# A change to a kernel

A Trainium2 kernel in raw Bass. Each change is traced through the code before it is run; then its result is given, and at the end why.

## The inputs

From the reference program:

~~~python
kernel_name = 'mk_gnn_ffn_d2_gnn_r8_8fb75c'
~~~

The reference program's inputs, by name, type and shape:

~~~text
x: float32 [1250, 512]
src: int32 [20000]
dst: int32 [20000]
edge_weight: float32 [20000]
L0_gnn_eps: float32 []
L0_gnn_W1: float32 [512, 1024]
L0_gnn_b1: float32 [1024]
L0_gnn_g1: float32 [1024]
L0_gnn_be1: float32 [1024]
L0_gnn_W2: float32 [1024, 512]
L0_gnn_b2: float32 [512]
L0_gnn_g2: float32 [512]
L0_gnn_be2: float32 [512]
L0_ffn_gate_w: float32 [1, 512, 8]
L0_ffn_experts: float32 [8, 512, 512]
L1_gnn_weight: float32 [512, 512]
L1_ffn_rw: float32 [7, 512]
L1_ffn_rb: float32 [7]
L1_ffn_w1: float32 [8, 512, 2048]
L1_ffn_b1: float32 [8, 2048]
L1_ffn_w2: float32 [8, 2048, 512]
L1_ffn_b2: float32 [8, 512]
~~~

## The kernel

This version passes the check below. Parts that the changes do not touch are left out, as marked.

~~~python
from contextlib import ExitStack
import numpy as np
import concourse.bass as bass
from concourse import mybir
F32 = mybir.dt.float32
F32R = mybir.dt.float32r
F16 = mybir.dt.float16
BF16 = mybir.dt.bfloat16
I32 = mybir.dt.int32
ACT = mybir.ActivationFunctionType
ALU = mybir.AluOpType
X = mybir.AxisListType.X
N = 1250
D = 512
TR = 125
NT = N // TR
# ... lines 17 to 27 left out
SLOTS = 2
# ... lines 29 to 37 left out
NE = 8
TOP = N // NE
PLACES = 160
NP = NE * PLACES
CH = PLACES // 2
NG = NP // 128
# ... lines 44 to 55 left out
DG_TOP, DG_STEP, DG_FIRST, DG_END = 0, 8, 16, 18
# ... lines 57 to 62 left out
C_SEL = C_W2K + NW
C_Q = C_SEL + 2 * SLOTS
C_G = C_Q + 128
C_TOKEN = C_G + NG
C_END = C_TOKEN + 2 * NT
def shape_constants():
# ... lines 69 to 83 left out
    c[:, C_SEL:C_Q] = (2 * p[:, None, None] + np.arange(2)[:, None] - np.arange(SLOTS)).reshape(128, 2 * SLOTS)
# ... lines 85 to 89 left out
    c[:, C_Q:C_G] = np.arange(128)
    c[:, C_G:C_TOKEN] = np.arange(NG)
    token = TR * np.arange(NT)[None] + p[:, None]
    c[:, C_TOKEN:] = np.stack([token // 128 * 128, token % 128], 2).reshape(128, 2 * NT)
    digits = np.zeros((128, DG_END), np.float32)
    tried = np.zeros((128, len(SHIFTS) + 1), np.float32)
    for r, s in enumerate(SHIFTS):
# ... lines 97 to 99 left out
        digits[:, DG_TOP + r] = np.where(used, TOP, 2 * N)
    for r in range(len(SHIFTS)):
        digits[:, DG_STEP + r] = (0 if r == HIGH - 1 else tried[:, r + 1]) - tried[:, r]
    digits[:, DG_FIRST] = tried[:, 0]
    digits[:, DG_FIRST + 1] = tried[:, HIGH]
    return c, digits
# ... lines 106 to 124 left out
class Steps:
    def __init__(self, semaphore):
        self.engine, self.semaphore, self.n = None, semaphore, 0
    def on(self, engine):
        self.engine = engine
        return self
    def mark(self, ins):
        ins.then_inc(self.semaphore, 1)
        self.n += 1
        return self.n
    def wait(self, n=None):
        self.engine.wait_ge(self.semaphore, self.n if n is None else n)
    def then(self, ins):
        n = self.mark(ins)
        self.wait()
        return n
# ... lines 141 to 145 left out
def phase_adjacency(nc, sem, g):
    RING = 3
    LOAD = 5
    room = Room(nc, g.scratch_at)
# ... lines 150 to 169 left out
    room = Room(nc, CUT_END)
# ... lines 171 to 177 left out
    at = Record()
# ... lines 179 to 208 left out
    later_loads = [
        (g.digits[:, :], g.bits_d), (g.eps0[:, :], g.gnn0_eps.partition_broadcast(128)),
# ... lines 211 to 247 left out
    with nc.Block() as block:
        @block.sync
        def _(sp):
# ... lines 251 to 253 left out
            sp.dma_start(g.edge_consts[:, :], g.consts_d[:, C_COL:C_Q]).then_inc(tables_loaded, 16)
# ... lines 255 to 262 left out
        def _(v):
            s = g.steps.on(v)
# ... lines 265 to 268 left out
            s.then(v.tensor_scalar(win_i[:, :], raw_i[:, 1, :], float(WIN_MUL), 0.0, ALU.mult, ALU.add))
# ... lines 270 to 278 left out
            s.then(v.tensor_scalar(scaled_i[:, :], raw_i[:, 0, :], float(SRC_MUL), float(16 << SRC_SHIFT),
                                   ALU.mult, ALU.add))
            s.then(v.tensor_single_scalar(high_i[:, :], scaled_i[:, :], SRC_SHIFT, ALU.logical_shift_right))
            s.mark(v.scalar_tensor_tensor(out=keylow[:, 1, :], in0=high_i[:, :], scalar=-float(TR),
                                          in1=raw_i[:, 0, :], op0=ALU.mult, op1=ALU.add))
            s.then(v.scalar_tensor_tensor(out=part_key[:, :], in0=win_i[:, :], scalar=float(KEY - WIN),
                                          in1=raw_i[:, 1, :], op0=ALU.mult, op1=ALU.add))
            at.keyed = s.mark(v.scalar_tensor_tensor(out=keylow[:, 0, :], in0=high_i[:, :], scalar=float(WIN),
# ... lines 287 to 290 left out
            s.then(v.tensor_scalar(meets1[:, :], ext[:, 0], g.rowno[0:NW, :], None, ALU.is_le))
# ... lines 292 to 299 left out
            s.then(v.tensor_scalar(lohi[:, 0:1], ends[:, 0:1], 256.0, float(NB - 1), ALU.add, ALU.min))
            at.diag = s.mark(v.tensor_scalar(diag[:, :], g.ident[0:NW, 0:NW], lohi[:, 0:1], None, ALU.mult))
            at.span = s.mark(v.scalar_tensor_tensor(out=span[:, :], in0=lohi[:, 1:2], scalar=-float(SLOTS),
# ... lines 303 to 305 left out
            at.chosen = s.mark(v.tensor_tensor(
                chosen[:, :, :, :].rearrange("q h u w -> q (h u) w"),
                g.psum[0:EQ, 2, 0:NW].unsqueeze(1).to_broadcast(shape),
                g.slot_at[0:EQ, :].unsqueeze(2).to_broadcast(shape), ALU.is_equal))
# ... lines 310 to 316 left out
            m, need = v.alloc_register("more_made_blocks"), v.alloc_register("more_used_needed")
# ... lines 318 to 323 left out
            for n in range(NSETS):
# ... lines 325 to 331 left out
                v.tensor_tensor(L[:, n % RING, 0:pairs], g.lows[0:EB, :].unsqueeze(1).to_broadcast(shape),
                                g.pair_low[:, windows, :].rearrange("p w u -> p (w u)").unsqueeze(2).to_broadcast(shape),
                                ALU.is_equal).then_inc(low_made, 1)
                if n == 0:
                    v.wait_ge(turned, KEY_PICKED)
                    s.then(v.tensor_tensor(g.pair_key[:, :, :].rearrange("p w u -> p u w"),
                                           picked(PICK_KEY).rearrange("p (u w) -> p u w", u=SLOTS),
                                           g.w2k[0:EB, :].unsqueeze(1).to_broadcast([EB, SLOTS, NW]), ALU.subtract))
# ... lines 340 to 342 left out
                v.tensor_tensor(E[:, n % RING, 0:pairs], g.columns[0:EB, :].unsqueeze(1).to_broadcast(shape),
                                g.pair_key[:, windows, :].rearrange("p w u -> p (w u)").unsqueeze(2).to_broadcast(shape),
                                ALU.is_equal).then_inc(column_made, 1)
                v.reg_mov(need, m)
                with v.Fori(0, extra[n % LOAD]) as k:
                    lo = load_first(v, first, n)
                    v.wait_ge(more_used, v.snap(need))
                    for j in range(pairs // SLOTS):
                        b = lo[j] + k
                        v.tensor_scalar(L_more[:, n % 2, j, :], g.lows[0:EB, :],
                                        g.by_block[:, 1, bass.ds(b + SLOTS, 1)], None, ALU.is_equal)
                        ins = v.tensor_scalar(E_more[:, n % 2, j, :], g.columns[0:EB, :],
                                              float(KEY * (n * SET + j + 1)),
                                              g.by_block[:, 0, bass.ds(b + SLOTS, 1)], ALU.add, ALU.is_equal)
                    ins.then_inc(more_made, 1)
                    v.reg_add(m, m, 1)
                    v.reg_add(need, m, 1)
# ... lines 360 to 388 left out
        def _(t):
            t.sem_inc(more_used, 2)
            t.sem_inc(drained, 2 * RING)
            t.wait_ge(g.steps.semaphore, at.spread)
# ... lines 393 to 397 left out
            t.wait_ge(g.steps.semaphore, at.keyed)
# ... lines 399 to 405 left out
            t.wait_ge(g.steps.semaphore, at.diag)
            t.matmul(g.psum[0:EQ, 2, 0:NW], g.ones[0:NW, 0:EQ], diag[:, :],
                     start=True, stop=True).then_inc(turned, 1)
            t.wait_ge(g.steps.semaphore, at.span)
            t.transpose(g.psum[0:1, ROWS, 0:NW], lohi[:, 0:1], g.ident[0:NW, 0:NW])
            t.transpose(g.psum[0:1, ROWS, NW:2 * NW], span[:, :], g.ident[0:NW, 0:NW]).then_inc(turned, 1)
            t.wait_ge(g.steps.semaphore, at.chosen)
# ... lines 413 to 417 left out
            t.wait_ge(g.steps.semaphore, at.blocks)
# ... lines 419 to 421 left out
            for n in range(NSETS):
# ... lines 423 to 429 left out
                if n in TILE_SET:
                    i = TILE_SET[n]
                    if i == 0:
                        t.wait_ge(g.steps.semaphore, at.vecs)
# ... lines 434 to 492 left out
        def _(a):
# ... lines 494 to 501 left out
            a.wait_ge(g.steps.semaphore, at.blocks)
# ... lines 503 to 597 left out
def phase_gnn0(nc, sem, g):
# ... lines 599 to 601 left out
    at = A1_END + A0_BYTES
# ... lines 603 to 608 left out
    room = Room(nc, A1_END + 2 * COLS)
# ... lines 610 to 654 left out
    with nc.Block() as block:
# ... lines 656 to 669 left out
        def _(q):
# ... lines 671 to 674 left out
            q.tensor_tensor(g.gate_part[:, :, :], by_tile, g.rstd[:, :].unsqueeze(2).to_broadcast(shape),
                            ALU.mult).then_inc(gate_step, 1)
            q.tensor_tensor(g.gate_base[:, :, :], g.shift[:, :].unsqueeze(2).to_broadcast(shape),
                            gate_sum.unsqueeze(1).to_broadcast(shape), ALU.mult).then_inc(gate_step, 1)
# ... lines 679 to 810 left out
        def _(v):
            s = g.steps.on(v)
# ... lines 813 to 879 left out
            norm1(KH0 - 1)
            for i in range(2, len(order2)):
                cut2(i)
            for b, (lo, hi) in enumerate(BLOCKS):
                for d in range(KD):
                    v.wait_ge(m2_drained, KD * b + d + 1)
                    made = s.mark(v.bn_stats(bn.stats[:, d * 3 + b, :], g.yT[:, d, lo:hi]))
                    if b == 2 and d:
                        s.wait(made - 1 if d == 1 else made - 2)
                        s.mark(v.bn_aggr(bn.mv4[:, d - 1, :], bn.stats[:, 3 * d - 3:3 * d, :]))
            s.wait(made)
            s.then(v.bn_aggr(bn.mv4[:, KD - 1, :], bn.stats[:, 3 * KD - 3:3 * KD, :]))
            bn_scale_shift(v, s, g, m2_var, m2_dev, 1, bn.mv4[:, :, 0], bn.mv4[:, :, 1], g.b2v[:, :], g.g2v[:, :],
                           g.be2v[:, :], bn.scale[:, 0:KD], None,
                           [bn.a[:, 0:KD], bn.b[:, 0:KD], bn.c[:, 0:KD], bn.d[:, 0:KD]])
            v.tensor_tensor(bn.shift[:, 0:KD], bn.b[:, 0:KD], g.be2v[:, :], ALU.add).then_inc(m2_scaled, 1)
def turn_y(g):
    def produce(t, i, out):
        for d in range(KD):
            ins = t.transpose(out[:, d * 128:(d + 1) * 128], g.yT[:, d, i * TR:(i + 1) * TR], g.ident[:, :])
        return ins
    return produce
def project(g):
    def produce(t, i, out):
        c = slice(i * TR, (i + 1) * TR)
        for k in range(KD):
            ins = cut_products(t, out, (g.gthi[:, k, c], g.gtlo[:, k, c]),
                               (g.WThi[:, k, :], g.WTlo[:, k, :]), k == 0, k == KD - 1)
        return ins
    return produce
def turn_groups():
    return [(t, c, min(4, NT - c)) for t in range(NT) for c in range(t, NT, 4)]
TURNS = len(turn_groups())
TURNS_IN_ROWS = 3
TURNS_IN_SINKHORN = TURNS_IN_ROWS + SINKHORN - 1
assert TURNS == TURNS_IN_SINKHORN + len(SHIFTS)
def turn_bank(i):
    if i < TURNS_IN_ROWS:
        return 4
    return 2 * (i % 3) if i < TURNS_IN_SINKHORN else 5
def turn_tensor(t, g, turned, moved, i):
    r, c0, n = turn_groups()[i]
    if i >= TURNS_IN_SINKHORN or 1 <= i < TURNS_IN_ROWS:
        t.wait_ge(moved, 2 * i)
    elif i >= TURNS_IN_ROWS + 2:
        t.wait_ge(moved, 2 * (i - 2))
    for j in range(n):
        t.transpose(g.psum[0:TR, turn_bank(i), j * TR:(j + 1) * TR],
                    g.A1T[0:TR, c0 + j, r * TR:(r + 1) * TR], g.ident[0:TR, 0:TR])
        ins = t.transpose(g.psum[0:TR, turn_bank(i) + 1, j * TR:(j + 1) * TR],
                          g.A1T[0:TR, r, (c0 + j) * TR:(c0 + j + 1) * TR], g.ident[0:TR, 0:TR])
    ins.then_inc(turned, 1)
def turn_scalar(a, g, turned, moved, i):
    r, c0, n = turn_groups()[i]
    a.wait_ge(turned, i + 1)
    a.activation(g.A1T[0:TR, r, c0 * TR:(c0 + n) * TR], g.psum[0:TR, turn_bank(i), 0:n * TR],
                 ACT.Copy).then_inc(moved, 1)
    a.wait_ge(moved, 2 * i + 1)
    a.activation(g.A1T[0:TR, c0:c0 + n, r * TR:(r + 1) * TR],
                 g.psum[0:TR, turn_bank(i) + 1, 0:n * TR].rearrange("p (c w) -> p c w", c=n),
                 ACT.Copy).then_inc(moved, 1)
def phase_route(nc, sem, g, produce, rows):
    room = Room(nc, g.route_at)
    P16 = room("plan_sixteen_times", [TR, NT, NE, 16], F32)
    above_c = room("above_candidate", [128, N], F32)
    assert room.next <= g.route_end
    room = Room(nc, g.route_at2)
    gates = room("gates", [TR, NT, NE], F32)
    gate_shift = room("gate_shift", [TR, NT, NE], F32)
    tables = room("place_tables", [128, C_END - C_Q], F32)
    tables16 = room("place_tables_bf16", [128, C_TOKEN - C_Q], BF16)
    hot_place = room("place_onehot", [TR, NT, 128], BF16)
    hot_group = room("group_onehot", [TR, NT, NG], BF16)
    token_part = room("token_by_group", [TR, NT, NG, 2], BF16)
    token = room("token_of_place_f32", [128, NG], F32)
    place_i = room("place_i", [TR, NT], I32)
    digits_i = room("place_digits_i", [TR, 2, NT], I32)
    digits = room("place_digits", [TR, 2, NT], BF16)
    plan = room("plan", [TR, NT, NE], F32)
    rank, chosen = (room(name, [TR, NE, NT], F32) for name in ("rank", "chosen"))
# ... lines 960 to 965 stand in the diff
    rcol = small("rcol", [TR, NE], F32)
    rowsum = small("rowsum", [TR, NT], F32)
    rrow = small("rrow", [TR, NT], F32)
    bits = small("threshold_bits", [128, 1], I32)
    low_bits = small("threshold_low_bits", [128, 1], I32)
    cand = small("candidate_bits", [128, 1], I32)
    count = small("count", [128, 1], F32)
    enough = small("enough", [128, 1], BF16)
    diag = small("threshold_diag", [128, NE], F32)
    need = small("need", [TR, NE], F32)
    place = small("place", [TR, NT], F32)
    is_out = small("is_out", [TR, NT], F32)
    at = Record()
    at.tried = [None] * len(SHIFTS)
    FIRST_COLUMNS = ((0, TR), (TR, BLOCKS[0][1]))
    ROWS_BEFORE_TURN = (5, 7, 9)
    produced = sem("c_produced")
    added = sem("c_added")
    stats = g.norm.next_rows()
    normed = sem("c_normed")
    to_sum = sem("r_to_sum")
    moved = sem("r_moved")
    to_count = sem("r_to_count")
    counted = sem("r_counted")
    back = sem("r_back")
    applied = sem("r_applied")
    turned_a = sem("r_turned_a")
# ... lines 993 to 998 stand in the diff
    by_expert = plan[:, :, :].rearrange("p t e -> p e t")
    def flat(ap):
        return ap.rearrange("p e t -> p (e t)")
    def make_bf16(v, s):
        for to, of in ((ident16, g.ident), (ones16, g.ones), (blk16, g.blk16)):
            s.mark(v.tensor_copy(to[:, :], of))
        s.mark(v.tensor_tensor(upto16[:, :], g.upto, g.ones, ALU.subtract))
        at.steps_made = s.mark(v.tensor_copy(step16[:, :], g.digits[:, DG_STEP:DG_END]))
    with nc.Block() as block:
        @block.vector
        def _(v):
            s = g.steps.on(v)
            at.applied = []
            for lo, hi in FIRST_COLUMNS:
                for d in range(KD // 2, KD):
                    at.scaled = s.mark(v.tensor_scalar(g.yT[:, d, lo:hi], g.yT[:, d, lo:hi], g.bn.scale[:, d:d + 1],
                                                       g.bn.shift[:, d:d + 1], ALU.mult, ALU.add))
                for d in range(KD // 2, KD):
                    s.wait(at.scaled - (KD - 1 - d))
                    last = s.mark(v.tensor_scalar(g.yT[:, d, lo:hi], g.yT[:, d, lo:hi], 0.0, None, ALU.max))
                at.applied.append(last)
            stat = []
            for i in range(NT):
                v.wait_ge(produced, i + 1)
                v.tensor_tensor(g.x_rows[:, i, :], g.x_rows[:, i, :], g.psum[0:TR, i % 4, :],
                                ALU.add).then_inc(added, 1)
                if i:
                    s.wait(stat[i - 1])
                    v.bn_aggr(g.meanvar[:, i - 1, :], g.stats[:, i - 1, :]).then_inc(stats.var, 1)
                v.wait_ge(added, i + 1)
                stat.append(s.mark(v.bn_stats(g.stats[:, i, :], g.x_rows[:, i, :])))
            def inverse(lo, hi):
                v.wait_ge(stats.dev, stats.after(hi - 1))
                v.reciprocal(g.rstd[:, lo:hi], g.dev[:, lo:hi]).then_inc(stats.inverse, hi - lo)
            def row_shift(lo, hi):
                v.wait_ge(stats.inverse, stats.after(hi - 1))
                v.scalar_tensor_tensor(out=g.shift[:, lo:hi], in0=g.meanvar[:, lo:hi, 0], scalar=-1.0,
                                       in1=g.rstd[:, lo:hi], op0=ALU.mult, op1=ALU.mult).then_inc(stats.ready, hi - lo)
            gate_sum = g.x_gates[:, NT * NE:(NT + 1) * NE]
            E = NT - 1
            early = [TR, E, NE]
            inverse(0, E)
            s.wait(stat[E])
            v.bn_aggr(g.meanvar[:, E, :], g.stats[:, E, :]).then_inc(stats.var, 1)
            row_shift(0, E)
            v.wait_ge(moved, 1)
            s.then(v.tensor_tensor(gates[:, :, :], g.gate_base[:, :, :],
                                   g.psum[0:TR, 7, 0:NT * NE].rearrange("p (t e) -> p t e", t=NT), ALU.add))
            at.scaled_gates = s.mark(v.tensor_tensor(
                gates[:, 0:E, :], gates[:, 0:E, :], g.rstd[:, 0:E].unsqueeze(2).to_broadcast(early), ALU.mult))
            v.wait_ge(stats.ready, stats.after(E - 1))
            at.shifts = s.mark(v.tensor_tensor(gate_shift[:, 0:E, :], g.shift[:, 0:E].unsqueeze(2).to_broadcast(early),
                                               gate_sum.unsqueeze(1).to_broadcast(early), ALU.mult))
            inverse(E, NT)
            s.wait(at.shifts)
            s.mark(v.tensor_tensor(gates[:, 0:E, :], gates[:, 0:E, :], gate_shift[:, 0:E, :], ALU.add))
            row_shift(E, NT)
            at.scaled_gates = s.mark(v.tensor_scalar(gates[:, E, :], gates[:, E, :], g.rstd[:, E:NT], None, ALU.mult))
            v.wait_ge(stats.ready, stats.after(E))
            s.wait(at.scaled_gates)
            s.then(v.scalar_tensor_tensor(out=gates[:, E, :], in0=gate_sum, scalar=g.shift[:, E:NT],
                                          in1=gates[:, E, :], op0=ALU.mult, op1=ALU.add))
            def cut_rest(e, i):
                half = slice(i % 2 * 256, (i % 2 + 1) * 256)
                v.wait_ge(w_hi, KD * e + i // 2 + 1)
                v.tensor_tensor((g.ewlo0, g.ewlo1)[e][:, i // 2, half], g.eraw[:, e, i // 2, half],
                                (g.ewhi0, g.ewhi1)[e][:, i // 2, half].bitcast(F32), ALU.subtract).then_inc(w_lo, 1)
            s.then(v.tensor_scalar(plan[:, :, :], gates[:, :, :], FLOOR, None, ALU.max))
            for i in range(SINKHORN):
                v.tensor_reduce(colsum[:, :], by_expert, X, ALU.add).then_inc(to_sum, 1)
                cut_rest(0, i)
                v.wait_ge(moved, i + 2)
                s.then(v.reciprocal(rcol[:, :], g.psum[0:TR, 6, 0:NE]))
                s.then(v.tensor_tensor(plan[:, :, :], plan[:, :, :], rcol[:, :].unsqueeze(1).to_broadcast([TR, NT, NE]),
                                       ALU.mult))
                s.then(v.tensor_reduce(rowsum[:, :], plan[:, :, :], X, ALU.add))
                s.then(v.reciprocal(rrow[:, :], rowsum[:, :]))
                s.then(v.tensor_tensor(plan[:, :, :], plan[:, :, :], rrow[:, :].unsqueeze(2).to_broadcast([TR, NT, NE]),
                                       ALU.mult))
            at.planned = []
            for lo in (0, NT // 2):
                at.planned.append(s.mark(v.tensor_copy(
                    P16[:, lo:lo + NT // 2, :, :],
                    plan[:, lo:lo + NT // 2, :].unsqueeze(3).to_broadcast([TR, NT // 2, NE, 16]))))
            make_bf16(v, s)
            v.wait_ge(moved, SINKHORN + 2)
            for r, shift in enumerate(SHIFTS):
                if r:
                    v.wait_ge(counted, r)
                if r < HIGH:
                    at.tried[r] = s.then(v.tensor_copy(cand[:, :], g.psum[:, 7, 16:17]))
                else:
                    if r == HIGH:
                        s.mark(v.tensor_copy(bits[:, :], g.psum[:, 7, 16:17]))
                    at.tried[r] = s.then(v.tensor_copy(low_bits[:, :], g.psum[:, 7, 17:18]))
                    s.then(v.tensor_tensor(cand[:, :], bits[:, :], low_bits[:, :], ALU.bitwise_or))
                s.then(v.tensor_scalar(above_c[:, :].rearrange("p (b c) -> p b c", b=5), V, cand[:, :].bitcast(F32),
                                       0.0, ALU.is_ge, ALU.add, accum_out=count[:, :]))
                v.tensor_scalar(enough[:, :], count[:, :], g.digits[:, DG_TOP + r:DG_TOP + r + 1], float(2**shift),
                                ALU.is_ge, ALU.mult).then_inc(to_count, 1)
                cut_rest(1, r)
            v.wait_ge(counted, len(SHIFTS))
            s.then(v.tensor_copy(low_bits[:, :], g.psum[:, 7, 17:18]))
            s.then(v.tensor_tensor(bits[:, :], bits[:, :], low_bits[:, :], ALU.bitwise_or))
# ... lines 1103 to 1109 stand in the diff
                                   X, ALU.add))
# ... lines 1111 to 1153 stand in the diff
        @block.tensor
        def _(t):
            def gate_products(i):
                for d in range(KD):
                    ins = t.matmul(g.psum[0:TR, 7, i * NE:(i + 1) * NE], g.yT[:, d, i * TR:(i + 1) * TR],
                                   g.gate[:, d, :], start=d == 0, stop=d == KD - 1)
                return ins
            for i in range(NT):
                if i < 2:
                    t.wait_ge(g.steps.semaphore, at.applied[i])
                    t.wait_ge(applied, KD // 2 * (i + 1))
                elif i in (3, 6):
                    t.wait_ge(applied, KD + KD * (i // 3))
                if i >= 4:
                    t.wait_ge(added, i - 3)
                produce(t, i, g.psum[0:TR, i % 4, :]).then_inc(produced, 1)
                ins = gate_products(i)
                if i in ROWS_BEFORE_TURN:
                    turn_tensor(t, g, turned_a, moved_a, ROWS_BEFORE_TURN.index(i))
            ins.then_inc(moved, 1)
            t.wait_ge(added, NT)
            for i in range(SINKHORN):
                t.wait_ge(to_sum, i + 1)
                t.matmul(g.psum[0:TR, 6, 0:NE], g.ones[0:TR, 0:TR], colsum[:, :], start=True,
                         stop=True).then_inc(moved, 1)
                if i < SINKHORN - 1:
                    turn_tensor(t, g, turned_a, moved_a, TURNS_IN_ROWS + i)
            t.wait_ge(moved_a, 2 * TURNS_IN_SINKHORN)
            for i in range(NT):
                if i in (0, NT // 2):
                    t.wait_ge(g.steps.semaphore, at.planned[i // (NT // 2)])
                if i == NT - 2:
                    t.wait_ge(g.steps.semaphore, at.steps_made)
                    for c in range(2):
                        t.matmul(g.psum[:, 7, 16 + c:17 + c], ident16[:, :],
                                 step16[:, DG_FIRST - DG_STEP + c:DG_FIRST - DG_STEP + c + 1], start=c == 0,
                                 stop=False, skip_group_check=True)
                ins = t.transpose(g.psum[:, i // 2, i % 2 * TR:(i % 2 + 1) * TR],
                                  P16[:, i, :, :].rearrange("p e c -> p (e c)"), g.ident[0:TR, 0:TR])
            ins.then_inc(moved, 1)
            for r in range(len(SHIFTS)):
                column = g.psum[:, 7, 16:17] if r < HIGH else g.psum[:, 7, 17:18]
                t.wait_ge(g.steps.semaphore, at.tried[r])
                t.matmul(column, ident16[:, :], step16[:, r:r + 1], start=False, stop=False, skip_group_check=True)
                turn_tensor(t, g, turned_a, moved_a, TURNS_IN_SINKHORN + r)
                t.wait_ge(to_count, r + 1)
                t.matmul(column, blk16[:, :], enough[:, :], start=False, stop=True,
                         skip_group_check=True).then_inc(counted, 1)
            def over_tokens(bank, weights, of):
                return t.matmul(g.psum[0:TR, bank, 0:NE * NT], weights[0:TR, 0:TR], flat(of[:, :, :]), start=True,
# ... lines 1204 to 1219 stand in the diff
        @block.scalar
        def _(a):
            def apply(columns, d):
                lo, hi = columns
                a.activation(g.yT[:, d, lo:hi], g.yT[:, d, lo:hi], ACT.Relu, bias=g.bn.shift[:, d:d + 1],
                             scale=g.bn.scale[:, d:d + 1]).then_inc(applied, 1)
            def deviations(lo, hi):
                a.wait_ge(stats.var, stats.after(hi - 1))
                a.activation(g.dev[:, lo:hi], g.meanvar[:, lo:hi, 1], ACT.Sqrt,
                             bias=g.eps_col[0:TR, :]).then_inc(stats.dev, hi - lo)
            def store_rows(t):
                a.wait_ge(stats.ready, stats.after(t))
                norm_rows(a, g, rows, t).then_inc(normed, 1)
            def cut_w(e, k):
                a.wait_ge(g.w_loaded[e], 16)
                a.activation((g.ewhi0, g.ewhi1)[e][:, k, :], g.eraw[:, e, k, :], ACT.Copy).then_inc(w_hi, 1)
            for columns in FIRST_COLUMNS:
                for d in range(KD // 2):
                    apply(columns, d)
            for columns in BLOCKS[1:]:
                for d in range(KD):
                    apply(columns, d)
            for i in range(TURNS_IN_ROWS):
                turn_scalar(a, g, turned_a, moved_a, i)
                if i < 2:
                    cut_w(0, i)
            deviations(0, NT - 1)
            deviations(NT - 1, NT)
            for i in range(SINKHORN - 1):
                turn_scalar(a, g, turned_a, moved_a, TURNS_IN_ROWS + i)
                if i < 2 * KD - 2:
                    cut_w((i + 2) // KD, (i + 2) % KD)
            for t in range(3):
                store_rows(t)
            for r in range(len(SHIFTS)):
                turn_scalar(a, g, turned_a, moved_a, TURNS_IN_SINKHORN + r)
                if 3 + r < NT:
                    store_rows(3 + r)
        @block.gpsimd
# ... lines 1259 to 1264 stand in the diff
                sp.dma_start(g.eraw[:, e], g.experts[e].rearrange("(k p) d -> p k d", p=128)).then_inc(
                    g.w_loaded[e], 16)
            sp.dma_start(tables[:, :], g.consts_d[:, C_Q:C_END]).then_inc(tables_in, 16)
            for e, of in ((0, range(3)), (1, range(3, NT))):
                for t in of:
                    sp.wait_ge(normed, t + 1)
                    sp.dma_start(g.c_d[t * TR:(t + 1) * TR, :], g.c_rows[:, t, :]).then_inc(g.c_stored, 16)
                sp.wait_ge(w_lo, len(SHIFTS) * (e + 1))
                sp.dma_start(g.eraw[:, e], g.experts[e + 2].rearrange("(k p) d -> p k d", p=128)).then_inc(
                    g.w_loaded[e], 16)
class Gather1:
    RING = 3
    EARLY = 3
    def __init__(self, sem, g):
        self.g = g
        self.hi_cut = sem("g1_hi")
        self.lo_cut = sem("g1_lo")
        self.used = sem("g1_used")
        self.summed = sem("g1_summed")
        self.t_hi = sem("g1_thi")
        self.t_lo = sem("g1_tlo")
        both = [(b, k) for k in range(NT - 2) for b in range(2)]
        self.order = both + [(b, k) for b in range(2) for k in (NT - 2, NT - 1)] + [(2, k) for k in range(NT)]
    def chunks_behind(self, k):
        return range(2 * k + 1, 2 * k + 3) if k >= 1 else ()
    def scalar_chunk(self, a, i):
        g, (b, k) = self.g, self.order[i]
        lo, hi = BLOCKS[b]
        if i >= self.RING:
            a.wait_ge(self.used, i - self.RING + 1)
        a.activation(g.a1hi[:, i % self.RING, 0:hi - lo], g.A1T[0:TR, k, lo:hi], ACT.Copy).then_inc(self.hi_cut, 1)
    def scalar_drain(self, a, b):
        g, (lo, hi) = self.g, BLOCKS[b]
        a.wait_ge(self.summed, b + 1)
        for d in range(KD):
            a.activation(g.gthi[:, d, lo:hi], g.psum[:, b % 2 * 4 + d, 0:hi - lo], ACT.Copy).then_inc(self.t_hi, 1)
    def scalar_rest(self, a):
        self.scalar_drain(a, 0)
        for i in range(2 * NT + 1, 3 * NT):
            if i == 2 * NT + 2:
                self.scalar_drain(a, 1)
            self.scalar_chunk(a, i)
    def vector_chunk(self, v, i):
        g, (b, k) = self.g, self.order[i]
        lo, hi = BLOCKS[b]
        v.wait_ge(self.hi_cut, i + 1)
        v.tensor_tensor(g.a1lo[:, i % self.RING, 0:hi - lo], g.A1T[0:TR, k, lo:hi],
                        g.a1hi[:, i % self.RING, 0:hi - lo].bitcast(F32), ALU.subtract).then_inc(self.lo_cut, 1)
    def vector_drain(self, v, b):
        g, (lo, hi) = self.g, BLOCKS[b]
        for d in range(KD):
            v.wait_ge(self.t_hi, b * KD + d + 1)
            v.tensor_tensor(g.gtlo[:, d, lo:hi], g.psum[:, b % 2 * 4 + d, 0:hi - lo],
                            g.gthi[:, d, lo:hi].bitcast(F32), ALU.subtract).then_inc(self.t_lo, 1)
    def vector_rest(self, v):
        self.vector_drain(v, 0)
        for i in range(2 * NT + 1, 3 * NT):
            if i == 2 * NT + 2:
                self.vector_drain(v, 1)
            self.vector_chunk(v, i)
    def tensor(self, t, rows_hi, rows_lo):
        g = self.g
        for i, (b, k) in enumerate(self.order):
            lo, hi = BLOCKS[b]
            moving = (g.a1hi[:, i % self.RING, 0:hi - lo], g.a1lo[:, i % self.RING, 0:hi - lo])
            def out(d):
                return g.psum[:, b % 2 * 4 + d, 0:hi - lo]
            def rows(part, d):
                return part[:, k, d * 128:(d + 1) * 128]
            if b == 2 and k == 0:
                t.wait_ge(self.t_lo, KD)
            t.wait_ge(self.lo_cut, i + 1)
            if i == 0:
                t.wait_ge(rows_hi, 1)
                for d in range(KD):
                    t.matmul(out(d), rows(g.r1hi, d), moving[0], start=True, stop=False)
                    t.matmul(out(d), rows(g.r1hi, d), moving[1], start=False, stop=False)
                t.wait_ge(rows_lo, 1)
                for d in range(KD):
                    ins = t.matmul(out(d), rows(g.r1lo, d), moving[0], start=False, stop=False)
# ... lines 1345 to 1353 left out
def phase_experts(nc, sem, g):
# ... lines 1355 to 1366 left out
    back = [sem(f"x_back{i}") for i in range(NG // 2 + 1)]
# ... lines 1368 to 1381 left out
    with nc.Block() as block:
        @block.gpsimd
        def _(q):
            q.wait_ge(g.c_stored, 16 * NT)
            for i in range(NG):
                q.indirect_dma_start(g.g_rows[:, i, :], None, g.c_d[:, :],
                                     bass.IndirectOffsetOnAxis(ap=g.token_of[:, i:i + 1], axis=0),
                                     bounds_check=N - 1, oob_is_err=False).then_inc(back[arrival(i)], 16)
            for i in range(4):
                q.wait_ge(stored[i], 16 * 4)
            q.wait_ge(x_lo, NG)
            for t in range(NT):
                q.indirect_dma_start(g.fetched_rows[:, t, :], None, g.results_d[:, :],
                                     bass.IndirectOffsetOnAxis(ap=g.place_from[:, t:t + 1], axis=0),
                                     bounds_check=NP - 1, oob_is_err=False).then_inc(fetched[fetch_of[t]], 16)
        @block.sync
        def _(sp):
            for c in range(2 * NE):
# ... lines 1400 to 1404 left out
                if c == NG:
                    sp.wait_ge(x_lo, NG)
# ... lines 1407 to 1410 left out
        def _(a):
# ... lines 1412 to 1421 left out
            for e in range(NE):
                if 1 <= e < NE - 1:
                    cut_w(e + 1)
                for h in range(2):
# ... lines 1426 to 1430 left out
                    if c + 2 < NG:
# ... lines 1432 to 1455 left out
        def _(v):
# ... lines 1457 to 1461 left out
            s = g.steps.on(v)
# ... lines 1463 to 1469 left out
            for e in range(NE):
                if 1 <= e < NE - 1:
                    cut_w(e + 1)
                for i in (2 * e + 2, 2 * e + 3):
                    if i < NG:
# ... lines 1475 to 1509 left out
        def _(t):
            def turn_x(i):
                t.wait_ge(back[arrival(i)], 16 if i < 2 else 32)
# ... lines 1513 to 1520 left out
            for e in range(NE):
# ... lines 1522 to 1524 left out
                for h in range(2):
# ... lines 1526 to 1535 left out
                    if c + 2 < NG:
# ... lines 1537 to 1549 left out
FORMS = 20
WFORMS = 18
def tree_buffers(nc, g, low, middle, high):
    room = Room(nc, low)
# ... lines 1554 to 1559 left out
    room.next = max(room.next, over.next)
# ... lines 1561 to 1569 left out
        at = room.next
        lo = room(f"w1_forms_lo{n}", [128, WFORMS, 128], F32R)
        return hi, lo, Room(nc, at)(f"w1_forms{n}", [128, WFORMS, 128], F32)
    room = Room(nc, middle)
# ... lines 1574 to 1581 left out
    room = Room(nc, high)
# ... lines 1583 to 1596 left out
def phase_tree(nc, sem, g, produce, rows):
# ... lines 1598 to 1631 left out
    active = sem("t_active")
# ... lines 1633 to 1692 left out
        for lo, hi in ((0, EVEN_ROWS), (EVEN_ROWS, TR)):
# ... lines 1694 to 1705 left out
    def form_high(i, j):
        half = FORMS // 2
        return g.xhi_first[:, i:j, :] if i < half else g.xhi_late[:, i - half:j - half, :]
    with nc.Block() as block:
# ... lines 1710 to 1745 left out
        def _(q):
# ... lines 1747 to 1782 left out
            q.tensor_tensor(g.pairs[:, :, :].rearrange("p t (n b) -> p t n b", n=2),
                            g.branch[:, :, :, 0:1].to_broadcast([TR, NT, 2, 2]), by_node[:, :, 1:3, :],
                            ALU.mult).then_inc(leaf_step, 1)
            q.wait_ge(leaf_step, 1)
            q.tensor_tensor(g.leaf[:, :, :].rearrange("p t (n b) -> p t n b", n=4),
                            g.pairs[:, :, :].unsqueeze(3).to_broadcast([TR, NT, 4, 2]), by_node[:, :, 3:7, :],
# ... lines 1789 to 1792 left out
        def _(a):
# ... lines 1794 to 1846 left out
            def gelu(G, which, b, j):
                to = slot_of(hid, G, b, j)
                a.wait_ge(mixed, summed(G, which))
                a.activation(to, to, ACT.Gelu, bias=bias(G, j)).then_inc(active, 1)
            def gelu_10(G):
                a.wait_ge(product, made(G, "A6"))
                wait_block_free(a, G, 2)
                a.activation(slot_of(hid, G, 2, 1), g.psum[:, B1, 0:width(2)], ACT.Gelu,
                             bias=bias(G, 1)).then_inc(active, 1)
            def high(G, b, j):
                a.wait_ge(active, activated(G, b, j))
# ... lines 1858 to 1864 left out
            def gelu_plain(b, j):
                a.wait_ge(opened, 2 * b + j + 1)
                a.activation(slot_of(hid, 0, b, j), g.psum[:, PLAIN_BANK[b][j], 0:width(b)], ACT.Gelu,
                             bias=bias(0, j)).then_inc(active, 1)
# ... lines 1869 to 1934 left out
        def _(t):
# ... lines 1936 to 1979 left out
            def first_layer(G):
# ... lines 1981 to 1987 left out
                if G == 1:
                    t.wait_ge(active, activated(0, 2, 0))
# ... lines 1990 to 1992 left out
                if G == 1:
                    t.wait_ge(active, activated(0, 2, 1))
# ... lines 1995 to 1997 left out
                if G > 1:
                    t.wait_ge(active, activated(G - 1, 2, 1))
# ... lines 2000 to 2065 left out
            t.wait_ge(active, activated(0, 0, 0))
# ... lines 2067 to 2069 left out
            t.wait_ge(active, activated(0, 0, 1))
# ... lines 2071 to 2086 left out
        def _(v):
# ... lines 2088 to 2196 left out
            s = g.steps.on(v)
# ... lines 2198 to 2338 left out
def gnn_ffn_kernel(nc, x, src, dst, edge_weight, gnn0_eps, gnn0_W1, gnn0_b1, gnn0_g1, gnn0_be1, gnn0_W2,
                   gnn0_b2, gnn0_g2, gnn0_be2, gate_w, experts, gnn1_weight, rw, rb, w1, b1, w2, b2,
                   consts_d, bits_d, out):
    with ExitStack() as ctx:
        def sem(name):
            return ctx.enter_context(nc.semaphore(name))
# ... lines 2345 to 2351 left out
        g.psum = ctx.enter_context(nc.psum_tensor("psum", [128, 8, 512], F32))
        g.x_loaded, g.W2_loaded = sem("x_loaded"), sem("W2_loaded")
        g.steps = Steps(sem("vector_steps"))
# ... lines 2355 to 2363 left out
        g.place0 = g.small[:, C_PLACE:C_PLACE + NE]
# ... lines 2365 to 2367 left out
        g.digits = keep("digits", [128, DG_END], F32)
# ... lines 2369 to 2383 left out
        g.token_of = keep("token_of_place", [128, NG], I32)
        g.place_from = keep("place_from", [TR, NT], I32)
# ... lines 2386 to 2405 left out
        room = Room(nc, REG)
        g.A1T = room("A1T", [128, NT, ND], F32)
        g.A0T = room("A0T", [128, NT, ND], BF16)
        g.edge_consts = room("edge_consts", [128, C_Q - C_COL], F32)
# ... lines 2410 to 2413 left out
        g.slot_at = g.edge_consts[:, C_SEL - C_COL:C_Q - C_COL]
# ... lines 2415 to 2423 left out
        room = Room(nc, CUT_END)
        g.thi = room("hT_hi", [128, KD, N], F32R)
        g.tlo = room("hT_lo", [128, KD, N], F32R)
        room = Room(nc, room.next + 32 + 2 * BW * 4 + 16)
# ... lines 2428 to 2434 left out
        room = Room(nc, A1_END)
# ... lines 2436 to 2442 left out
        room = Room(nc, g.y_at + COLS)
        room = Room(nc, places_at)
        g.g_rows = room("rows_by_place", [128, NG, D], F32)
# ... lines 2446 to 2458 left out
        room = Room(nc, A1_END)
# ... lines 2460 to 2502 left out
~~~

## The check

Each version is built for the chip and then run in the instruction-level simulator with its race detector on. The run must end, and the outputs must be finite and agree with the reference within bounds. A version can fail by a data race, a semaphore race, a deadlock, NaN or inf, wrong values, a read of memory that it has not written, or a refusal by the build. The simulator fills memory that was never written with NaN and refuses most reads of bytes that still belong to an earlier tile.

## Change 1, to the kernel above

~~~diff
--- before.py
+++ after.py
@@ -960,6 +960,7 @@
     above, equal, active = (room(name, [TR, NE, NT], BF16) for name in ("above", "equal", "active"))
     ident16, ones16, upto16, blk16 = (room(name, [128, 128], BF16) for name in (
         "identity_bf16", "ones_bf16", "upto_bf16", "groups_bf16"))
+    place16 = room("first_places_bf16", [TR, NE, NT], BF16)
     step16 = room("digit_steps_bf16", [128, DG_END - DG_STEP], BF16)
     small = Room(nc, g.route_small)
     colsum = small("colsum", [TR, NE], F32)
@@ -993,6 +994,8 @@
     moved_a = sem("r_moved_a")
     tables_in = sem("r_tables_in")
     tables_cut = sem("r_tables_cut")
+    parted = sem("r_parted")
+    grouped = sem("r_grouped")
     w_hi = sem("r_w_hi")
     w_lo = sem("r_w_lo")
     V = g.psum[:, 0:5, 0:2 * TR]
@@ -1103,7 +1106,7 @@
             at.threshold = s.mark(v.tensor_scalar(diag[:, :], g.first16[:, :], bits[:, :].bitcast(F32), None, ALU.mult))
             v.wait_ge(back, 1)
             least = g.psum[0:TR, 7, 0:NE].unsqueeze(2).to_broadcast([TR, NE, NT])
-            s.mark(v.tensor_tensor(above[:, :, :], by_expert, least, ALU.is_gt))
+            at.above = s.mark(v.tensor_tensor(above[:, :, :], by_expert, least, ALU.is_gt))
             at.compared = s.mark(v.tensor_tensor(equal[:, :, :], by_expert, least, ALU.is_equal))
             v.wait_ge(back, 2)
             s.mark(v.tensor_reduce(need[:, :], g.psum[0:TR, 7, 0:NE * NT].rearrange("p (e t) -> p e t", e=NE),
@@ -1111,43 +1114,39 @@
             def running():
                 s.then(v.tensor_tensor_scan(flat(rank[:, :, :]), g.not_first_tile[0:TR, :],
                                             g.psum[0:TR, 6, 0:NE * NT], 0.0, ALU.mult, ALU.add))
-                s.then(v.tensor_tensor(flat(rank[:, :, :]), flat(rank[:, :, :]), g.psum[0:TR, 5, 0:NE * NT],
-                                       ALU.add))
-            running()
-            s.then(v.tensor_scalar(need[:, :], need[:, :], -1.0, float(TOP), ALU.mult, ALU.add))
+                return s.then(v.tensor_tensor(flat(rank[:, :, :]), flat(rank[:, :, :]),
+                                              g.psum[0:TR, 5, 0:NE * NT], ALU.add))
+            v.wait_ge(back, 3)
+            at.ranked = running()
             s.then(v.tensor_tensor(rank[:, :, :], rank[:, :, :], need[:, :].unsqueeze(2).to_broadcast([TR, NE, NT]),
-                                   ALU.is_le))
-            s.then(v.tensor_tensor(rank[:, :, :], rank[:, :, :], equal[:, :, :], ALU.mult))
+                                   ALU.add))
+            s.then(v.scalar_tensor_tensor(out=rank[:, :, :], in0=rank[:, :, :], scalar=float(TOP),
+                                          in1=equal[:, :, :], op0=ALU.is_le, op1=ALU.mult))
             s.then(v.tensor_tensor(chosen[:, :, :], above[:, :, :], rank[:, :, :], ALU.add))
             at.active = s.mark(v.scalar_tensor_tensor(out=active[:, :, :], in0=by_expert, scalar=0.5,
                                                       in1=chosen[:, :, :], op0=ALU.is_gt, op1=ALU.mult))
             s.then(v.tensor_reduce(is_out[:, :], chosen[:, :, :].rearrange("p e t -> p t e"), X, ALU.add))
             s.then(v.tensor_scalar(is_out[:, :], is_out[:, :], 1.0, None, ALU.add))
             s.then(v.reciprocal(is_out[:, :], is_out[:, :]))
-            v.wait_ge(back, 3)
+            v.wait_ge(back, 4)
             running()
-            s.then(v.tensor_tensor(rank[:, :, :], rank[:, :, :],
-                                   g.place0[0:TR, :].unsqueeze(2).to_broadcast([TR, NE, NT]), ALU.add))
             s.then(v.tensor_tensor(rank[:, :, :], rank[:, :, :], active[:, :, :], ALU.mult))
             s.then(v.tensor_reduce(place[:, :], rank[:, :, :].rearrange("p e t -> p t e"), X, ALU.max))
-            s.mark(v.tensor_scalar(g.place_from[:, :], place[:, :], -1.0, 0.0, ALU.add, ALU.max))
             s.then(v.tensor_scalar(place_i[:, :], place[:, :], -1.0, None, ALU.add))
             s.mark(v.tensor_single_scalar(digits_i[:, 0, :], place_i[:, :], 127, ALU.bitwise_and))
             s.then(v.tensor_single_scalar(digits_i[:, 1, :], place_i[:, :], 7, ALU.logical_shift_right))
-            s.then(v.tensor_copy(digits[:, :, :], digits_i[:, :, :]))
+            at.digits = s.then(v.tensor_copy(digits[:, :, :], digits_i[:, :, :]))
             v.wait_ge(tables_cut, 1)
-            s.then(v.tensor_tensor(hot_group[:, :, :], digits[:, 1, :].unsqueeze(2).to_broadcast([TR, NT, NG]),
-                                   tables16[0:TR, C_G - C_Q:C_TOKEN - C_Q].unsqueeze(1).to_broadcast([TR, NT, NG]),
-                                   ALU.is_equal))
-            numbers = tables[0:TR, C_TOKEN - C_Q:].rearrange("p (t a) -> p t a", a=2)
-            s.mark(v.tensor_tensor(token_part[:, :, :, :], hot_group[:, :, :].unsqueeze(3).to_broadcast([TR, NT, NG, 2]),
-                                   numbers.unsqueeze(2).to_broadcast([TR, NT, NG, 2]), ALU.mult))
-            at.hot = s.mark(v.tensor_tensor(hot_place[:, :, :], digits[:, 0, :].unsqueeze(2).to_broadcast([TR, NT, 128]),
-                                            tables16[0:TR, 0:128].unsqueeze(1).to_broadcast([TR, NT, 128]),
-                                            ALU.is_equal))
+            at.hot = []
+            for lo in (0, NT // 2):
+                half = [TR, NT // 2, 128]
+                at.hot.append(s.mark(v.tensor_tensor(
+                    hot_place[:, lo:lo + NT // 2, :], digits[:, 0, lo:lo + NT // 2].unsqueeze(2).to_broadcast(half),
+                    tables16[0:TR, 0:128].unsqueeze(1).to_broadcast(half), ALU.is_equal)))
+            s.mark(v.tensor_scalar(g.place_from[:, :], place[:, :], -1.0, 0.0, ALU.add, ALU.max))
             s.mark(v.scalar_tensor_tensor(out=g.share[:, :], in0=place[:, :], scalar=1.0, in1=is_out[:, :],
                                           op0=ALU.min, op1=ALU.mult))
-            v.wait_ge(back, 4)
+            v.wait_ge(back, 5)
             s.then(v.tensor_reduce(token[:, :], g.psum[:, 0, 0:2 * NG].rearrange("p (g a) -> p g a", a=2),
                                    X, ALU.add))
             s.mark(v.tensor_copy(g.token_of[:, :], token[:, :]))
@@ -1204,16 +1203,23 @@
                                 stop=True)
             t.wait_ge(g.steps.semaphore, at.threshold)
             t.matmul(g.psum[0:TR, 7, 0:NE], g.ones[:, 0:TR], diag[:, :], start=True, stop=True).then_inc(back, 1)
+            t.wait_ge(moved_a, 2 * TURNS)
+            t.wait_ge(g.steps.semaphore, at.above)
+            over_tokens(7, ones16, above).then_inc(back, 1)
             t.wait_ge(g.steps.semaphore, at.compared)
-            t.wait_ge(moved_a, 2 * TURNS)
-            over_tokens(7, ones16, above)
             over_tokens(6, ones16, equal)
             over_tokens(5, upto16, equal).then_inc(back, 1)
+            t.wait_ge(tables_cut, 2)
+            t.wait_ge(g.steps.semaphore, at.ranked)
+            t.matmul(g.psum[0:TR, 5, 0:NE * NT], ident16[0:TR, 0:TR], flat(place16[:, :, :]), start=True, stop=False)
             t.wait_ge(g.steps.semaphore, at.active)
             over_tokens(6, ones16, active)
-            over_tokens(5, upto16, active).then_inc(back, 1)
-            t.wait_ge(g.steps.semaphore, at.hot)
+            t.matmul(g.psum[0:TR, 5, 0:NE * NT], upto16[0:TR, 0:TR], flat(active[:, :, :]), start=False,
+                     stop=True).then_inc(back, 1)
+            t.wait_ge(parted, 1)
             for i in range(NT):
+                if i in (0, NT // 2):
+                    t.wait_ge(g.steps.semaphore, at.hot[i // (NT // 2)])
                 ins = t.matmul(g.psum[:, 0, 0:2 * NG], hot_place[:, i, :],
                                token_part[:, i, :, :].rearrange("p g a -> p (g a)"), start=i == 0, stop=i == NT - 1)
             ins.then_inc(back, 1)
@@ -1259,6 +1265,17 @@
         def _(q):
             q.wait_ge(tables_in, 16)
             q.tensor_copy(tables16[:, :], tables[:, 0:C_TOKEN - C_Q]).then_inc(tables_cut, 1)
+            q.tensor_copy(place16[:, :, :], g.place0[0:TR, :].unsqueeze(2).to_broadcast([TR, NE, NT])).then_inc(
+                tables_cut, 1)
+            q.wait_ge(tables_cut, 2)
+            q.wait_ge(g.steps.semaphore, at.digits)
+            q.tensor_tensor(hot_group[:, :, :], digits[:, 1, :].unsqueeze(2).to_broadcast([TR, NT, NG]),
+                            tables16[0:TR, C_G - C_Q:C_TOKEN - C_Q].unsqueeze(1).to_broadcast([TR, NT, NG]),
+                            ALU.is_equal).then_inc(grouped, 1)
+            numbers = tables[0:TR, C_TOKEN - C_Q:].rearrange("p (t a) -> p t a", a=2)
+            q.wait_ge(grouped, 1)
+            q.tensor_tensor(token_part[:, :, :, :], hot_group[:, :, :].unsqueeze(3).to_broadcast([TR, NT, NG, 2]),
+                            numbers.unsqueeze(2).to_broadcast([TR, NT, NG, 2]), ALU.mult).then_inc(parted, 1)
         @block.sync
         def _(sp):
             for e in range(2):
~~~

### Trace

1. The diff, hunk by hunk.
 - `place16` [125, 8, 10] BF16 is added between `blk16` and `step16`: 160 bytes a partition.
 - Semaphores `parted` and `grouped` are added.
 - `at.above` names the mark of the `above` comparison.
 - Vector: waits on `back` become 1 to 5, `running` returns its mark, and the `need` arithmetic is folded. The `place0` add goes away, the two group-table products leave, `hot_place` is made in two halves, and `g.place_from` is written later.
 - Tensor: the bank 7 product of `above` is issued on its own, bank 5 is opened with `place16`, and the last loop waits on `parted` and on each half of `at.hot`.
 - GpSimd: makes `place16`, `hot_group` and `token_part`.

2. Space. `place16` costs 8*10*2 = 160 bytes and shifts only `step16` behind it. The end of that room is not printed, so no total can be formed. The growth is small and gives no finding.

3. Counts on `back`. Tensor increments it after the threshold product (1), `over_tokens(7, ones16, above)` (2), `over_tokens(5, upto16, equal)` (3), the closing `active` product (4) and the last token product (5). Vector waits 1, 2, 3, 4, 5 in that order. Each increment sits on a matmul, and the Trainium skill's TensorE page says matmuls complete in program order, so `back` 3 also covers the bank 6 product in front of it. The counts agree.

4. Does the new order form a cycle? Tensor's wait on `at.ranked` needs Vector's first `running`, which needs `back` 3, already issued. `at.active` follows on Vector without any further wait on Tensor. `at.digits` needs `back` 4. GpSimd needs `at.digits`, then gives `parted`, and Tensor then gives `back` 5. Vector makes both halves of `hot_place` after `tables_cut` 1, which hangs only on the table load. There is no cycle.

5. Bank 7 around the threshold. Tensor writes `g.psum[0:TR, 7, 0:NE]`, which is columns 0 to 7 of bank 7, and raises `back` to 1. Vector then runs `at.above = s.mark(v.tensor_tensor(above[:, :, :], by_expert, least, ALU.is_gt))` followed by `at.compared = s.mark(v.tensor_tensor(equal[:, :, :], by_expert, least, ALU.is_equal))`. Both read `least`, a broadcast view of columns 0 to 7 of bank 7. Call the first mark n; the second is n+1.
 Before the change Tensor waited for `at.compared`, n+1, before `over_tokens(7, ones16, above)`. After it the lines are `t.wait_ge(moved_a, 2 * TURNS)`, `t.wait_ge(g.steps.semaphore, at.above)`, `over_tokens(7, ones16, above).then_inc(back, 1)`, and only then the wait for `at.compared`.
 The product writes `g.psum[0:TR, bank, 0:NE * NT]`, columns 0 to 79 of bank 7, with start=True. Columns 0 to 7 are the bytes of `least`.

6. Is anything else holding that product until `equal` has read bank 7? The step semaphore at n says only that `above` is complete. `equal` is issued right behind it and raises the count to n+1 at its own completion. `moved_a` is raised by Scalar's turns, whose final value of 2*TURNS comes from copies out of banks 5 and 6 and carries no order with Vector's comparison. `back` 1 is raised by Tensor itself before both reads. Nothing closes the question: the write to bank 7 and the read of `least` by `equal` are unordered. When the count reaches n, Vector starts `equal` and Tensor starts the product at about the same time, on the same bank and the same partitions. The Trainium skill's PSUM page says a TensorE write and a VectorE read of one bank and quadrant at once collide, even on disjoint columns; here the columns are also the same.

7. Banks 5 and 6 afterwards. The first `running` reads bank 6 in the scan and bank 5 in the add. Tensor waits `at.ranked`, the mark of the add, before opening bank 5 again with `place16`. Bank 6 is rewritten after `at.active`, which is later still. The closing product has start=False and adds over the same 80 columns. These are ordered.

8. Values of the folded arithmetic. Before, rank <= TOP - count_above; now rank + count_above <= TOP, on small integers, then times `equal`. Both give the same result. `need` is marked, and the first `s.then` in `running` waits for all marks before `need` is read. For `place16` the cast to bf16 matters: the lines that fill `C_PLACE` are left out. If the bases are multiples of 160, the largest is 1120 = 35*32, which needs six significant bits and is exact. The matmul with `ident16` then adds the base to the position in fp32, the sum the removed line made.

9. GpSimd operands. `tables`, `g.place0`, `digits`, `hot_group` and `token_part` are all SBUF, so the rule that GpSimd has no PSUM access is kept. `digits` is complete at `at.digits`; `tables16` and `place16` are covered by `tables_cut` 2; `hot_group` is waited for through `grouped` 1 before it is read. Tensor reads `token_part` after `parted` 1. Vector's `tables_cut` 1 follows the first of two increments from one queue, and it reads only `tables16`.

10. `hot_place` halves. `NT // 2` is 5: tiles 0 to 4 and 5 to 9. Tensor waits `at.hot[0]` at i = 0 and `at.hot[1]` at i = 5, so i = 4 reads the first half and i = 9 the second. `place_from` moved later reads `place`, which no later printed line rewrites. This place holds.

11. Weighing. The counts, the arithmetic and the GpSimd handoffs hold in the printed lines. The one fault is the early bank 7 product, released by `at.above` while `equal` still has to read `least` from those columns. The missing order exists on every schedule, and it is met before any wrong value could reach an output. The forecast is a data race on PSUM bank 7 between Tensor's write and Vector's `is_equal` read.

Verdict before the run: it fails with a data race (chance of passing: 4 in 100).

### Result

The version was refused by the build.

~~~text
AssertionError: tensor_tensor on nc.gpsimd: is_equal with in0 dt.bfloat16, in1 dt.bfloat16 and out dt.bfloat16 has no Pool-engine datapath: with a floating-point out the Pool engine runs only pow, or add, subtract and mult on floating-point inputs (neuron-cc: NCC_IBIR766 "the Pool engine only supports pow/add/subtract/mult for float TensorTensor", or NCC_IXCG966 / NCC_IXCG083 when in0 is a 32- or 64-bit integer); use nc.vector.tensor_tensor
  line 2517, in kernel: gnn_ffn_kernel(nc, **drams)
  line 2475, in gnn_ffn_kernel: phase_route(nc, sem, g, turn_y(g), g.c_rows)
  line 1264, in phase_route: @block.gpsimd
  line 1272, in _: q.tensor_tensor(hot_group[:, :, :], digits[:, 1, :].unsqueeze(2).to_broadcast([TR, NT, NG]),
~~~

## Trying a fix

The build stops at the GpSimd `q.tensor_tensor` that makes `hot_group`: its operation is `is_equal`, with both inputs and the output bf16, and the message allows a floating-point output only pow, add, subtract or mult there. Change 1 moved this comparison from Vector. The repair here runs it on Vector and orders GpSimd's reader behind it. The `token_part` product is a mult and may stay on GpSimd, so a step mark replaces `grouped`. No other printed GpSimd tensor operation is a comparison. The refusal came before any run and left the fault of trace steps 5 and 6 standing: `at.above` releases the bank 7 product while `equal` still reads `least` in columns 0 to 7. That product has to wait for `at.compared`; its own `back` increment can stay.

~~~diff
--- before.py
+++ after.py
@@ -996,5 +996,4 @@
     tables_cut = sem("r_tables_cut")
     parted = sem("r_parted")
-    grouped = sem("r_grouped")
     w_hi = sem("r_w_hi")
     w_lo = sem("r_w_lo")
@@ -1107,5 +1106,5 @@
             v.wait_ge(back, 1)
             least = g.psum[0:TR, 7, 0:NE].unsqueeze(2).to_broadcast([TR, NE, NT])
-            at.above = s.mark(v.tensor_tensor(above[:, :, :], by_expert, least, ALU.is_gt))
+            s.mark(v.tensor_tensor(above[:, :, :], by_expert, least, ALU.is_gt))
             at.compared = s.mark(v.tensor_tensor(equal[:, :, :], by_expert, least, ALU.is_equal))
             v.wait_ge(back, 2)
@@ -1136,6 +1135,9 @@
             s.mark(v.tensor_single_scalar(digits_i[:, 0, :], place_i[:, :], 127, ALU.bitwise_and))
             s.then(v.tensor_single_scalar(digits_i[:, 1, :], place_i[:, :], 7, ALU.logical_shift_right))
-            at.digits = s.then(v.tensor_copy(digits[:, :, :], digits_i[:, :, :]))
+            s.then(v.tensor_copy(digits[:, :, :], digits_i[:, :, :]))
             v.wait_ge(tables_cut, 1)
+            at.grouped = s.mark(v.tensor_tensor(
+                hot_group[:, :, :], digits[:, 1, :].unsqueeze(2).to_broadcast([TR, NT, NG]),
+                tables16[0:TR, C_G - C_Q:C_TOKEN - C_Q].unsqueeze(1).to_broadcast([TR, NT, NG]), ALU.is_equal))
             at.hot = []
             for lo in (0, NT // 2):
@@ -1205,7 +1207,6 @@
             t.matmul(g.psum[0:TR, 7, 0:NE], g.ones[:, 0:TR], diag[:, :], start=True, stop=True).then_inc(back, 1)
             t.wait_ge(moved_a, 2 * TURNS)
-            t.wait_ge(g.steps.semaphore, at.above)
+            t.wait_ge(g.steps.semaphore, at.compared)
             over_tokens(7, ones16, above).then_inc(back, 1)
-            t.wait_ge(g.steps.semaphore, at.compared)
             over_tokens(6, ones16, equal)
             over_tokens(5, upto16, equal).then_inc(back, 1)
@@ -1268,11 +1269,6 @@
             q.tensor_copy(place16[:, :, :], g.place0[0:TR, :].unsqueeze(2).to_broadcast([TR, NE, NT])).then_inc(
                 tables_cut, 1)
-            q.wait_ge(tables_cut, 2)
-            q.wait_ge(g.steps.semaphore, at.digits)
-            q.tensor_tensor(hot_group[:, :, :], digits[:, 1, :].unsqueeze(2).to_broadcast([TR, NT, NG]),
-                            tables16[0:TR, C_G - C_Q:C_TOKEN - C_Q].unsqueeze(1).to_broadcast([TR, NT, NG]),
-                            ALU.is_equal).then_inc(grouped, 1)
             numbers = tables[0:TR, C_TOKEN - C_Q:].rearrange("p (t a) -> p t a", a=2)
-            q.wait_ge(grouped, 1)
+            q.wait_ge(g.steps.semaphore, at.grouped)
             q.tensor_tensor(token_part[:, :, :, :], hot_group[:, :, :].unsqueeze(3).to_broadcast([TR, NT, NG, 2]),
                             numbers.unsqueeze(2).to_broadcast([TR, NT, NG, 2]), ALU.mult).then_inc(parted, 1)
~~~

Vector now makes the comparison, and GpSimd waits for its mark before the allowed product. `at.grouped` is set before the GpSimd body is traced and needs only `digits` and `tables_cut` 1, so no cycle arises. The five `back` increments stay, and bank 7 is rewritten only after both reads of `least`. The risks left are the unprinted space end behind `place16`, the mixed bf16 and fp32 mult on GpSimd, and the unprinted `C_PLACE` values; they look modest. Chance of passing: 83 in 100.

The patched version passed the check.

The pass confirms that the build accepts the comparison on Vector and the product on GpSimd; the patched version was not run on a chip. The patch cures the fault. It gives up the comparison on GpSimd and the early start of the bank 7 product. "That product has to wait for `at.compared`" holds while its output stays in bank 7; with the output, and the reduction into `need` that reads it, moved to bank 4, last read by the counting, the wait for `at.above` could stand. No run tested that hunk alone.

## Why change 1 failed

The rule comes from the build: the Pool engine's `tensor_tensor` with a floating-point output has no comparison, and the check is made while the instruction is traced, whatever its waits and memories. Before the change this comparison stood on Vector, which protected it. For the bank 7 hunk the rule is that the write must be ordered behind every earlier reader of the bytes it overwrites and, against a collision on the chip, behind other engines' accesses to the same bank and quadrant; the wait for `at.compared` did so for both comparisons before the change.

On a chip. The build refuses this version, so no program exists and nothing reaches a chip.

On a chip. The build refuses this version, so no program exists and nothing reaches a chip.

The trace in hindsight. Step 9 went wrong. It checked memory and ordering for the GpSimd operands and took it for granted that an ALU operation moved from Vector is available on GpSimd. The diff prints `ALU.is_equal` in the moved lines, and `digits`, `tables16` and `hot_group` are declared BF16. Set against the Pool engine's rule for a floating-point output, these decide the case before a run.

Steps 5 and 6 found a separate fault that follows from the printed waits. It was never run, since the build refused the failing version, and the patched version does not have it: the bank 7 product waits for `at.compared` there. Step 11 was false in calling this race the one fault and in forecasting a data race as the failure: a refusal by the build comes before any simulated access.

To carry over. When a change moves a `tensor_tensor` from Vector to GpSimd, check the ALU operation together with the input and output dtypes, besides the memory and the waits. A race found elsewhere cannot be the first failure if the build refuses an instruction.
